# A change to a kernel

A Trainium2 kernel in raw Bass. Each change is traced through the code before it is run; then its result is given, and at the end why.

## The inputs

From the reference program:

~~~python
kernel_name = 'mk_conv_attn_hybrid_d2_conv_nhwc128_r2_4745e6'
~~~

The reference program's inputs, by name, type and shape:

~~~text
x: float32 [8, 32, 32, 64]
L0_conv_kernel: float32 [3, 3, 64, 64]
L0_conv_bias: float32 [64]
L0_conv_offset_w: float32 [3, 3, 64, 18]
L0_conv_offset_b: float32 [18]
L1_attn_Wq: float32 [64, 64]
L1_attn_bq: float32 [64]
L1_attn_Wk: float32 [64, 64]
L1_attn_bk: float32 [64]
L1_attn_Wv: float32 [64, 64]
L1_attn_bv: float32 [64]
L1_ffn_gate_w: float32 [32, 64]
L1_ffn_gate_b: float32 [32]
L1_ffn_weight1: float32 [32, 65, 256]
L1_ffn_weight2: float32 [32, 257, 64]
~~~

## The kernel

This version passes the check below. Parts that the changes do not touch are left out, as marked.

~~~python
from contextlib import ExitStack
import numpy as np
import concourse.bass as bass
from concourse import mybir
F32 = mybir.dt.float32
BF16 = mybir.dt.bfloat16
I32 = mybir.dt.int32
ALU = mybir.AluOpType
ACT = mybir.ActivationFunctionType
AX = mybir.AxisListType
B, H, W, C = 8, 32, 32, 64
T = H * W
P = 128
NT = T // P
BR = P // W
K = 3
NCH = NT + 1
HALO = 3
PR = 38
OCH = 2 * K * K
HB = 512
E, HID, TOP = 32, 256, 8
GI = P // E
NG = B // GI
LIMIT = 2.0
# ... lines 26 to 31 stand in the diff
PIECES = T // PW
REACH = 5
WQ, WK, WV = 0, P, 2 * P
VW = C + 1
WCOLS = WV + 2 * VW
def constants():
    p = np.arange(P)
    r, w = p // W, p % W
    ident = np.eye(P)
# ... lines 41 to 44 left out
    half = np.full((P, NT), -0.5)
# ... lines 46 to 55 left out
    at, cols = {"early": sum(parts[n].shape[1] for n in ("ident", "same", "diff", "half"))}, 0
    for n, a in parts.items():
        at[n] = (cols, cols + a.shape[1])
# ... lines 59 to 64 left out
def build(nc, dram, out):
    table, at = constants()
    x_blk = dram["x"].rearrange("b (t r) w c -> b (r w) t c", r=BR)
    near = nc.dram_tensor("near", (B, PIECES, K * K, KINDS * PW), F32, kind="Internal").ap()
    images = nc.dram_tensor("images", (B, C, T), F32, kind="Internal").ap()
    shifts = nc.dram_tensor("shifts", (B, P, 2 * P), F32, kind="Internal").ap()
    with ExitStack() as ctx:
        def sb(name, shape, dt=F32):
            return ctx.enter_context(nc.sbuf_tensor(name, shape, dt))
        def sem(name):
            return ctx.enter_context(nc.semaphore(name))
        const = sb("const", [P, table.shape[1]])
        def cst(name):
            return const[:, at[name][0]:at[name][1]]
        tok = sb("tok", [P, B, NT, C])
        wrow = sb("wrow", [P, 2, WCOLS])
        gate = sb("gate", [P, E + 1])
        s_past = sem("s_past")
        psum = ctx.enter_context(nc.psum_tensor("psum", [P, 8, HB], F32))
        ln2 = sb("ln2", [P, B, NT, C])
        logit_rows = sb("logits", [P, NG, T])
        logits = [logit_rows[:, g, :] for g in range(NG)]
        pm = sb("pm", [P, NG, T])
        with ExitStack() as conv:
            def csb(name, shape, dt=F32):
                return conv.enter_context(nc.sbuf_tensor(name, shape, dt))
            def csem(name):
                return conv.enter_context(nc.semaphore(name))
            img = csb("img", [P, 2, PR, W])
            flag = csb("flag", [1, 1], I32)
            kern = csb("kern", [P, K, K * C])
# ... lines 96 to 112 stand in the diff
        self.near, self.images, self.shifts, self.x_blk, self.s_past = near, images, shifts, x_blk, s_past
# ... lines 114 to 117 left out
        self.tents = sb("tents", [P, 2, KINDS * PW])
# ... lines 119 to 121 left out
        self.mx = sb("mx", [P, B + 1])
# ... lines 123 to 151 left out
    def tents_kept(self, eng, b):
        eng.wait_ge(self.s_near, 16 * 8 * (b + 1))
# ... lines 154 to 163 left out
        src = self.psum[C * h:C * h + C, self.bank(b), :].rearrange("c (q n) -> c q n", n=P)
# ... lines 165 to 200 left out
        pool.tensor_tensor(gs[:, 4:5], gs[:, 3:4], self.cst("half")[0:C, 0:1], ALU.pow).then_inc(self.s["rstd"], 1)
# ... lines 202 to 204 left out
        img, ow_pair, ow_last = self.img, self.ow_pair, self.ow_last
# ... lines 206 to 253 left out
    def largest_in_row(self, pe):
        pe.wait_ge(self.s["m1"], 1)
        pe.transpose(self.psum[0:1, 0, 0:P], self.mx[:, B:B + 1], self.cst("ident")).then_inc(self.s["m2"], 1)
    def largest_shift(self, dve):
        dve.wait_ge(self.s["m2"], 1)
        dve.tensor_reduce(self.mrow[:, 0:1], self.psum[0:1, 0, 0:P].rearrange("p (j c) -> p j c", c=32)[:, :, 0:K * K],
                          AX.XY, ALU.max).then_inc(self.s["m3"], 1)
# ... lines 261 to 267 stand in the diff
    KX = K * W
    NG4 = B * PIECES
    STG, RING, ZRING = 3, 4, 3
    RROWS = RING * BR
    DIAG = (RROWS + 1) * W
    WN = K * REACH * RROWS * W
    with ExitStack() as ctx:
        def sb(name, shape, dt=F32):
            return ctx.enter_context(nc.sbuf_tensor(name, shape, dt))
        def sem(name):
            return ctx.enter_context(nc.semaphore(name))
        stage = sb("stage", [P, STG, K, KINDS, PW])
        wring = sb("wring", [P, WN + DIAG])
        zring = sb("zring", [P, ZRING, BR, K * C])
        conv_sb = sb("conv_sb", [P, 2 * HB])
        exact = sb("exact", [P, 3, P], BF16)
        norm_tmp = sb("norm_tmp", [P, 2, NT, C])
        norm = Norm(sb, sem, cst, "an", norm_tmp, s_past)
        norm2 = Norm(sb, sem, cst, "rn", norm_tmp, s_past)
        u = sb("u", [P, 2, NT, C])
        keys = sb("keys", [P, HB])
# ... lines 289 to 293 left out
        prob = sb("prob", [P, 2, T])
        pT = sb("pT", [P, DEEP, T])
        oT = sb("oT", [P, HB])
# ... lines 297 to 308 left out
        late = (kern[:, :, :].rearrange("p a b -> p (a b)"), kbias[:, :], wrow[:, :, :].rearrange("p a b -> p (a b)"),
                gate[:, :])
        s_ones, s_exact, s_less, s_amm, s_asb = (sem(f"c_{n}") for n in ("ones", "exact", "less", "amm", "asb"))
# ... lines 312 to 318 stand in the diff
        slow_x = flat_stage[:, 0:XN]
        xpart = slow_x.rearrange("p (t x k q) -> p t x k q", t=NT, x=K, k=K)
        wt = zring.rearrange("p s r f -> p (s r f)")[:, 0:K * P].rearrange("p (x q) -> p x q", x=K)
# ... lines 322 to 326 left out
        pieces = [(slice(0, 2), slice(c, c + 1)) for c in range(NCH)]
        pieces += [(slice(2, 3), slice(c, min(c + 2, NCH))) for c in range(0, NCH, 2)]
        NP = len(pieces)
        def alone(a):
            return isinstance(a, int) and a == B - 1
# ... lines 332 to 457 left out
        def stands(at, name, n):
            return at.get(name, -1) == n
# ... lines 460 to 480 left out
        def load_flag(eng):
            return eng.value_load(flag[0:1, 0:1], min_val=0, max_val=1)
        def alive(b):
            return not isinstance(b, int) or 0 <= b < B
# ... lines 485 to 487 left out
        def image(a):
            return a % B
# ... lines 490 to 499 left out
        def pool_norm(pool, a, before):
            pool.wait_ge(s["ln2"], before)
            norm.gpsimd(pool, tok[:, image(a)], u[:, a % 2, :, 1:], a, s["ln"], s["pv"],
                        ONE + max(a - 1, 0) * (NT // 2), 1)
        def pool_norm2(pool, a, before):
# ... lines 505 to 514 stand in the diff
            dx = stage[0:KX, q % STG, :, 0, :]
            if step == 0:
                act.wait_ge(s_stage[q % STG], K * 16 * (q // STG + 1))
                act.activation(dx, dx, ACT.Abs, bias=cst("negx")[0:KX, 0:1]).then_inc(f["abs"], 1)
# ... lines 519 to 570 left out
        def act_turn(act, b):
            at, late, past = turn_tables(ACT_TURN, ACT_LAST, ACT_LATE, b)
            for n in range(at["n"]):
# ... lines 574 to 595 left out
                if b == B and stands(at, "choice", n):
                    choice.exponentials(act)
        def dve_attention(dve, a, n, at):
            if stands(at, "sum", n):
# ... lines 600 to 612 stand in the diff
                dve.tensor_copy(asked[:, 1, :], psum[:, 1, :]).then_inc(s["k_sb"], 1)
            t = which(at, "max", n)
            if t is not None:
                dve.wait_ge(s["sc"], ONE + a * NT + t + 1)
                dve.tensor_reduce(negmax[:, t:t + 1], wide(t, a), AX.XY, ALU.max, negate=True).then_inc(s["mx"], 1)
            if stands(at, "share", n):
                weighted = psum[:, 6:8, 0:NT // 2 * VW].rearrange("p k (i f) -> p k i f", f=VW)
                share = rsum[:, :].rearrange("p (k i) -> p k i", k=2)
# ... lines 621 to 623 left out
                dve.tensor_tensor(att[:, :, :].rearrange("p (k i) f -> p k i f", k=2), weighted[:, :, :, 0:C],
                                  share.unsqueeze(3).to_broadcast([P, 2, NT // 2, C]), ALU.mult).then_inc(s["at"], 1)
            if stands(at, "x2", n):
                dve.wait_ge(s["at"], ONE + a + 1)
                dve.tensor_tensor(tok[:, image(a)], tok[:, image(a)], att[:, :, :], ALU.add).then_inc(s["x2"], 1)
# ... lines 629 to 641 stand in the diff
            rows = wring[0:KX, 0:WN].rearrange("p (k d r) -> p k d r", k=K, d=REACH)
            place = slice(q % RING * PW, (q % RING + 1) * PW)
# ... lines 644 to 650 left out
        def dve_turn(dve, b):
# ... lines 652 to 838 left out
        def pe_turn(pe, b):
            touched = set()
            at, late, past = turn_tables(PE_TURN, PE_LAST, PE_LATE, b)
            for n in range(at["n"]):
# ... lines 843 to 861 left out
                if stands(at, "back", n) and alive(b - 1):
                    conv_back(pe, b - 1)
                if alive(b - 2):
# ... lines 865 to 876 stand in the diff
            sync.wait_ge(s_again, 16 * (B + 1))
            for b in range(B):
                sync.wait_ge(s["g_x1"], ONE + b)
                sync.dma_start(prep.rows(0), images[b].rearrange("c (h w) -> c h w", w=W)).then_inc(s["g_img"], 16)
# ... lines 881 to 886 stand in the diff
                pool.wait_ge(s["g_offs"], ONE + b + 1)
# ... lines 888 to 896 left out
        def act_again(act):
# ... lines 898 to 929 left out
        def dve_again(dve):
# ... lines 931 to 964 left out
                    dve_attention(dve, a, n, DVE_TURN)
# ... lines 966 to 971 stand in the diff
                pe.wait_ge(s["g_img"], ONE + b * 48 + 48)
# ... lines 973 to 1002 left out
                for q in range(4):
                    ins = pe.transpose(psum[:, 3, q * P:(q + 1) * P], conv_sb[:, q * P:(q + 1) * P], ident)
                ins.then_inc(s["g_xo"], 1)
            pe.wait_ge(s["g_x1"], ONE + B)
# ... lines 1007 to 1015 stand in the diff
                again(eng)
        with nc.Block() as block:
            @block.sync
            def _(sync):
                for b in range(2):
                    prep.load(sync, b)
                for name, dst in zip(late_names, late):
                    sync.dma_start(dst, dram[name]).then_inc(s_late, 16)
                for b in range(2, B):
                    prep.load(sync, b)
                for x in starts[0::3]:
                    sync.sem_inc(x, ONE)
                prep.second_half(sync, 0)
                prep.second_half(sync, 1)
                for q in range(NG4 + 4 * PIECES):
                    b, p = divmod(q, PIECES)
                    if p == 0 and b < B:
                        prep.keep_tents(sync, b)
                    if q < NG4:
                        load_piece(sync, q)
                    if p == 4 and 1 <= b and b + 1 < B:
                        prep.second_half(sync, b + 1)
# ... lines 1038 to 1044 stand in the diff
                pool.wait_ge(prep.s["pad0"], 1)
                pool.memset(u[:, :, :, 0:1], 1.0).then_inc(s_ones, 1)
                for x in starts[1::3]:
                    pool.sem_inc(x, ONE)
                pool.wait_ge(s_ones, 1)
# ... lines 1050 to 1058 stand in the diff
                act.dma_start(const[:, early:], dram["const"][:, early:]).then_inc(s_rest, 16)
                for name, dst in zip(soon_names, soon):
                    act.dma_start(dst, dram[name]).then_inc(s_rest, 16)
                act.wait_ge(prep.s["pad0"], 1)
                for b in range(2):
                    prep.keep_raw(act, b, 0)
                act.wait_ge(s_rest, 16 * (1 + len(soon)))
                act.wait_ge(s_late, 16 * len(late))
                prep.leave(act, 0)
                for step in range(2):
                    prep.tent(act, 0, step)
                for q in range(2):
                    keep_rows(act, q)
                for q in range(3):
                    column_tents(act, q, 0)
# ... lines 1074 to 1082 stand in the diff
                    dve.sem_inc(x, ONE)
                dve.wait_ge(prep.s["pad0"], 1)
                for b in range(2):
                    prep.keep_raw(dve, b, 1)
                    prep.statistics(dve, b)
                    prep.scales(dve, b)
                dve.wait_ge(s_rest, 16 * (1 + len(soon)))
                dve.tensor_copy(exact[:, 0, :], ident).then_inc(s_exact, 1)
                dve.tensor_copy(exact[:, 1, :], mask).then_inc(s_exact, 1)
                dve.memset(exact[:, 2, :], NEG).then_inc(s_exact, 1)
                dve.wait_ge(s_late, 16 * len(late))
                dve.tensor_tensor(wrow[:, 0, :], wrow[:, 0, :], wrow[:, 1, :], ALU.subtract).then_inc(s_less, 1)
                prep.distances(dve, 0)
# ... lines 1096 to 1104 stand in the diff
                prep.to_channels(pe, 0)
                prep.group_sums(pe, 0)
                prep.to_channels(pe, 1)
                pe.wait_ge(s_rest, 16 * (1 + len(soon)))
                pe.wait_ge(s_late, 16 * len(late))
                prep.group_sums(pe, 1)
                pe.wait_ge(prep.s["gcp"], 1)
                prep.offsets(pe, 0)
                pe.wait_ge(s_exact, 3)
                pe.wait_ge(s_ones, 1)
                pe.wait_ge(prep.s["off_sb"], 1)
                for q in range(2):
                    if q > 0:
                        pe.wait_ge(f["z_sb"], q)
                    mix_rows(pe, q)
                pe.wait_ge(s_less, 1)
# ... lines 1121 to 1129 stand in the diff
        self.small = sb(tag + "_small", [P, 3, NT])
        self.half = cst("half")
        self.s_past = s_past
        (self.s_sum, self.s_mean, self.s_xc, self.s_sq, self.s_var, self.s_eps,
         self.s_rstd) = (sem(f"{tag}_{n}") for n in ("sum", "mean", "xc", "sq", "var", "eps", "rstd"))
    def sums(self, dve, src, b):
        small = self.small
        dve.tensor_reduce(small[:, 0, :], src, AX.X, ALU.add).then_inc(self.s_sum, 1)
        dve.wait_ge(self.s_sum, b + 1)
        dve.tensor_scalar(small[:, 0, :], small[:, 0, :], -1.0 / C, None, ALU.mult).then_inc(self.s_mean, 1)
    def squares(self, dve, b):
# ... lines 1141 to 1146 stand in the diff
            return x.unsqueeze(2).to_broadcast([P, NT, n])
        pool.wait_ge(self.s_mean, b + 1)
        pool.wait_ge(done, ONE + b)
        pool.sem_inc(self.s_past, 1)
        pool.tensor_tensor(xc, src, spread(small[:, 0, :]), ALU.add).then_inc(self.s_xc, 1)
# ... lines 1152 to 1156 left out
        pool.wait_ge(self.s_eps, b + 1)
        pool.tensor_tensor(small[:, 2, :], small[:, 2, :], self.half, ALU.pow).then_inc(self.s_rstd, 1)
        pool.wait_ge(self.s_rstd, b + 1)
        pool.wait_ge(free, uses)
        pool.tensor_tensor(dst, xc[:, :, skip:], spread(small[:, 2, :], C - skip), ALU.mult).then_inc(done, 1)
# ... lines 1162 to 1364 stand in the diff
    kp = np.zeros((P, K, K * C), np.float32)
    for k, half in ((0, 0), (1, C), (2, 0)):
# ... lines 1367 to 1373 left out
    kbias = np.tile(f["L0_conv_bias"], 2).reshape(P, 1)
    lower = np.concatenate([f["L0_conv_bias"], np.zeros(C, np.float32)]).reshape(P, 1)
    wrow = np.zeros((P, 2, WCOLS), np.float32)
    for at, w, bias in ((WQ, f["L1_attn_Wq"], f["L1_attn_bq"]), (WK, f["L1_attn_Wk"], f["L1_attn_bk"])):
# ... lines 1378 to 1383 left out
    for h in range(2):
        cols = slice(WV + VW * h, WV + VW * h + C)
        wrow[C * h, 0, cols] = f["L1_attn_bv"]
        wrow[C * h, 0, WV + VW * h + C] = 1.0
        wrow[C * h + 1:C * h + C, 0, cols] = f["L1_attn_Wv"][1:]
# ... lines 1389 to 1400 stand in the diff
        "ow_pair": ow[0:2].reshape(P, K, 32),
# ... lines 1402 to 1407 left out
        "gate": np.concatenate([np.tile(f["L1_ffn_gate_w"].T, (2, 1)),
                                np.tile(f["L1_ffn_gate_b"], P // E)[:, None]], 1),
# ... lines 1410 to 1416 stand in the diff
    from concourse.bass_utils import run_bass_kernel_spmd
    nc = bacc.Bacc("TRN2", target_bir_lowering=False, num_devices=1)
    arrays = {f"in_{k}": np.ascontiguousarray(v) for k, v in lay_out(inputs).items()}
    dram = {k[3:]: nc.dram_tensor(k, a.shape, F32, kind="ExternalInput").ap() for k, a in arrays.items()}
# ... lines 1421 to 1423 left out
~~~

## The check

Each version is built for the chip and then run in the instruction-level simulator with its race detector on. The run must end, and the outputs must be finite and agree with the reference within bounds. A version can fail by a data race, a semaphore race, a deadlock, NaN or inf, wrong values, a read of memory that it has not written, or a refusal by the build. The simulator fills memory that was never written with NaN and refuses most reads of bytes that still belong to an earlier tile.

## Change 1, to the kernel above

~~~diff
--- before.py
+++ after.py
@@ -26,6 +26,7 @@
 WIN = 2 * BR
 GN_EPS, LN_EPS = 1e-5, 1e-5
 NEG = -2.0 ** 43
+LOWEST = -2.0 ** 127
 ONE = 1
 KINDS = 6
 PW = BR * W
@@ -96,17 +97,7 @@
             kbias = csb("kbias", [P, 2])
             prep = Offsets(csb, csem, cst, psum, tok, img, flag, near, images, shifts, x_blk, s_past)
             convolve_and_attend(nc, dram, cst, const, at, psum, tok, x_blk, prep, near, images, shifts, img, flag, kern,
-                                kbias, wrow, gate, ln2, logits, pm, s_past)
-        w1 = sb("w1", [C + 1, E, HID])
-        w2 = sb("w2", [P, 2, E, C])
-        b2 = sb("b2", [P, E * E // P, C])
-        pick = sb("pick", [P, NG, P + E - P // E])
-        s_w = sem("s_w")
-        lhs = sb("lhs", [C + 1, E, E])
-        route(nc, dram, cst, psum, ln2, logits, pm, lhs, w1, w2, b2, pick, s_w, s_past)
-        expert_out = sb("expert_out", [P, NG, GI, C])
-        mlp(nc, cst, psum, w1, w2, b2, pick, s_w, lhs, expert_out)
-        combine(nc, psum, tok, pm, expert_out, out)
+                                kbias, wrow, gate, ln2, logits, pm, s_past, out)
 class Offsets:
     def __init__(self, sb, sem, cst, psum, tok, img, flag, near, images, shifts, x_blk, s_past):
         self.cst, self.psum, self.tok, self.img, self.flag = cst, psum, tok, img, flag
@@ -261,7 +252,7 @@
         dve.wait_ge(self.s["m3"], 1)
         dve.tensor_scalar(self.flag[:, :], self.mrow[:, 0:1], LIMIT, None, ALU.is_ge).then_inc(self.s["m4"], 1)
 def convolve_and_attend(nc, dram, cst, const, at, psum, tok, x_blk, prep, near, images, shifts, img, flag, kern, kbias, wrow,
-                        gate, ln2, logits, pm, s_past):
+                        gate, ln2, logits, pm, s_past, out):
     ident, mask, fold = cst("ident"), cst("mask"), cst("fold")
     DEEP = 4
     XN = NT * K * K * W
@@ -312,7 +303,11 @@
         f = {n: sem("f_" + n) for n in "img abs tx w_ok z_mm z_sb mm conv_ok xo".split()}
         s_stage = [sem(f"f_stage{n}") for n in range(STG)]
         flat_stage = stage.rearrange("p s k n q -> p (s k n q)")
-        choice = Choice(sb, sem, "r0", logits[0], pm[:, 0, :], [flat_stage[:, n * T:(n + 1) * T] for n in range(3)])
+        flat_zring = zring.rearrange("p s r f -> p (s r f)")
+        flat_img = img.rearrange("p n r w -> p (n r w)")
+        choice = Choice(sb, sem, "r0", logits[0], pm[:, 0, :], [flat_zring[:, n * T:(n + 1) * T] for n in range(2)])
+        choice1 = Choice(sb, sem, "r1", logits[1], pm[:, 1, :], [flat_img[:, n * T:(n + 1) * T] for n in range(2)])
+        norm_late = conv_sb.rearrange("p (n t c) -> p n t c", n=2, t=NT)
         kp = flat_stage[:, XN:XN + K * K * C].rearrange("p (k f) -> p k f", k=K)
         off = prob[:, 0, 0:NT * OCH].rearrange("p (t o) -> p t o", t=NT)
         mix = wring[:, 0:K * NCH * K * C].rearrange("p (k c f) -> p k c f", k=K, c=NCH)
@@ -505,10 +500,12 @@
             pool.wait_ge(s["ln"], before)
             norm2.gpsimd(pool, tok[:, image(a)], ln2[:, image(a)], a, s["ln2"], s["xt2"], ONE + a)
         def pool_turn(pool, b):
-            if alive(b - 1):
+            if alive(b - 1) and b < B:
                 pool_norm(pool, b - 1, ONE + max(b - 2, 0))
-            if alive(b - 2):
-                pool_norm2(pool, b - 2, ONE + min(b, B))
+            if b == B:
+                norm.root(pool, B - 1)
+            if alive(b - 2) and b <= B:
+                pool_norm2(pool, b - 2, ONE + min(b, B - 1))
             if alive(b) and alive(b + 2):
                 prep.normalise(pool, b + 2)
         def column_tents(act, q, step):
@@ -600,13 +597,18 @@
                 dve.wait_ge(s["x1"], ONE + a + 1)
                 dve.sem_inc(s_past, 1)
                 norm.sums(dve, tok[:, image(a)], a)
-            if stands(at, "squares", n):
+                if alone(a):
+                    norm.vector(dve, norm_late, tok[:, image(a)], u[:, a % 2, :, 1:], a, s["ln"], s["pv"],
+                                ONE + (a - 1) * (NT // 2), 1)
+            if stands(at, "squares", n) and not alone(a):
                 norm.squares(dve, a)
             if stands(at, "sum2", n):
                 dve.wait_ge(s["x2"], ONE + a + 1)
                 dve.sem_inc(s_past, 1)
                 norm2.sums(dve, tok[:, image(a)], a)
-            if stands(at, "squares2", n):
+                if alone(a):
+                    norm2.vector(dve, norm_late, tok[:, image(a)], ln2[:, image(a)], a, s["ln2"], s["xt2"], ONE + a)
+            if stands(at, "squares2", n) and not alone(a):
                 norm2.squares(dve, a)
             if stands(at, "query", n):
                 dve.wait_ge(s["qk"], ONE + a + 1)
@@ -629,13 +631,14 @@
         def dve_choice(dve, step, run=0):
             if step == 0:
                 dve.wait_ge(s["lg_sb"], ONE + run * B + GI)
-                choice.largest(dve)
+                dve.wait_ge(f["mm"], 2 * PIECES * B)
+                choice.largest(dve, run)
             if step == 1:
-                choice.probabilities(dve, run)
+                choice.mark(dve, run)
             if step == 2:
-                choice.top_values(dve, run)
+                choice.taken(dve, run)
             if step == 3:
-                choice.mark(dve, run)
+                choice.share(dve, run)
             if step == 4:
                 choice.keep(dve, run)
         def weights(dve, q, ky):
@@ -865,12 +868,16 @@
                     pe_attention(pe, b - 2, n + past, late)
                 if alive(b - 1):
                     pe_attention(pe, b - 1, n, at)
+        def load_experts(sync):
+            for name, dst in (("w1", w1), ("w2", w2), ("b2", b2), ("pick", pick)):
+                sync.dma_start(dst, dram[name]).then_inc(s_w, 16)
         def fast_path_over(eng):
             eng.wait_ge(s["lg_sb"], ONE + B)
             eng.wait_ge(s["ln2"], ONE + B)
             eng.wait_ge(choice.s_tk, 1)
         def sync_again(sync):
             fast_path_over(sync)
+            sync.wait_ge(s_w, 16 * 4)
             for b in range(B):
                 sync.dma_start(tok[:, b, :, :], x_blk[b]).then_inc(s_again, 16)
             sync.dma_start(kp, dram["kp"]).then_inc(s_again, 16)
@@ -881,6 +888,9 @@
                 sync.dma_start(img[C:P, 0, HALO - 1:HALO - 1 + H, :],
                                images[b].rearrange("c (h w) -> c h w", w=W)).then_inc(s["g_img"], 16)
                 sync.dma_start(prep.offT[:, :, :], shifts[b].rearrange("p (h q) -> p h q", h=2)).then_inc(s["g_img"], 16)
+            sync.wait_ge(s["lg_sb"], ONE + 2 * B)
+            sync.wait_ge(choice.s_tk, 2)
+            load_experts(sync)
         def pool_again(pool):
             fast_path_over(pool)
             with pool.Fori(0, B) as b:
@@ -966,6 +976,8 @@
             for step in range(5):
                 dve_choice(dve, step, 1)
             dve.wait_ge(choice.s_tk, 2)
+            dve.wait_ge(s["lg_sb"], ONE + 2 * B)
+            dve.wait_ge(s_w, 2 * 16 * 4)
         def pe_again(pe):
             fast_path_over(pe)
             with pe.Fori(0, B) as b:
@@ -1007,9 +1019,168 @@
             for a in range(B, 2 * B):
                 for n in range(2 * PE_TURN["n"]):
                     pe_attention(pe, a, n, PE_TURN)
-        def unless_near(eng, again):
+            pe.wait_ge(s_w, 2 * 16 * 4)
+            pe.wait_ge(choice.s_tk, 2)
+        STRIPS = P // E
+        NI = E // STRIPS
+        w1 = wring[0:C + 1, 0:E * HID].rearrange("p (e f) -> p e f", e=E)
+        w2 = flat_stage[:, 0:2 * E * C].rearrange("p (f e c) -> p f e c", f=2, e=E)
+        b2 = flat_stage[:, 2 * E * C:2 * E * C + 2 * C]
+        pick = flat_stage[:, 2 * E * C + 2 * C:2 * E * C + 2 * C + NG * 2 * P].rearrange("p (g i q) -> p g i q", g=NG, i=2)
+        flat_pT = pT.rearrange("p d t -> p (d t)")
+        takenT = flat_pT[:, 0:NG * T].rearrange("p (g t q) -> p g t q", g=NG, t=NT)
+        h_sb = flat_pT[:, NG * T:NG * T + NI * HID].rearrange("p (i f) -> p i f", i=NI)
+        hT = prob.rearrange("p n t -> p (n t)").rearrange("p (i f q) -> p i f q", i=NI, f=2)
+        lhs = prep.tents.rearrange("p h n -> p (h n)")[0:C + 1, 0:E * E + 2 * E]
+        pooled = oT[:, 0:NG * C]
+        outs = keys[:, 0:2 * C].rearrange("p (i c) -> p i c", i=2)
+        rows_out = keys[:, 2 * C:4 * C].rearrange("p (g c) -> p g c", g=NG)
+        BLOCK = 4 * E + 2 * STRIPS
+        s_w = sem("s_w")
+        r = {n: sem("r_" + n) for n in "tt tT tV po pS pt pA pV h gelu t hT o out moved rows y xA xD stA stS pad".split()}
+        layer1 = psum[:, 0:4, :].rearrange("p a q -> p (a q)").rearrange("p (i q) -> p i q", i=NI)
+        ON_ACT, ON_DVE = (2, 3, 6, 7), (0, 1, 4, 5)
+        out_tok = out.rearrange("b (t r) w c -> (r w) b t c", r=BR)
+        def expert_columns(i2, part, width):
+            return lhs[part, i2 * 4 * STRIPS * E:i2 * 4 * STRIPS * E + 4 * BLOCK].rearrange(
+                "c (i s) -> c i s", s=BLOCK)[:, :, 0:STRIPS * E].rearrange("c i (j k) -> c i j k", k=E)[:, :, :, width]
+        def pooled_columns(g, i2):
+            return (expert_columns(i2, slice(0, C), slice(GI * g, GI * g + GI)),
+                    psum[0:C, 6 + g, 0:P].rearrange("c (u i j) -> c i j u", u=GI, i=NI)[:, 4 * i2:4 * i2 + 4, :, :])
+        def pool_tail(pool):
+            prep.tents_kept(pool, B - 1)
+            pool.memset(lhs, 0.0).then_inc(r["pad"], 1)
+            pool.wait_ge(r["pad"], 1)
+            for i2 in range(2):
+                pool.memset(expert_columns(i2, slice(C, C + 1), slice(0, B)), 1.0).then_inc(r["pad"], 1)
+                pool.wait_ge(r["pad"], 2 + i2)
+        def dve_tail(dve):
+            dve.wait_ge(s["lg_sb"], ONE + B)
+            choice1.largest(dve)
+            choice1.mark(dve)
+            choice1.taken(dve)
+            choice1.share(dve)
+            choice1.keep(dve)
+            dve.wait_ge(r["tt"], 4)
+            dve.tensor_copy(takenT[:, 1, 4:NT, :].rearrange("p t q -> p (t q)"), psum[:, 3, :]).then_inc(r["tV"], 1)
+            dve.wait_ge(r["pad"], 3)
+            dve.wait_ge(r["pt"], NG)
+            for i2 in range(2):
+                dst, src = pooled_columns(NG - 1, i2)
+                dve.tensor_copy(dst, src).then_inc(r["pV"], 1)
+            for n in range(NI // 2):
+                dve.wait_ge(r["t"], n + 1)
+                dve.tensor_copy(hT[:, 2 * n:2 * n + 2].rearrange("p i f q -> p (i f q)"), psum[:, 4 + n, :]
+                                ).then_inc(r["hT"], 1)
+            dve.wait_ge(r["o"], 1)
+            dve.wait_ge(s_w, 16 * 4)
+            dve.tensor_tensor(outs.rearrange("p i c -> p (i c)"), psum[:, 0, 0:2 * C], b2, ALU.add).then_inc(r["out"], 1)
+            dve.wait_ge(r["moved"], 1)
+            dve.tensor_copy(rows_out.rearrange("p g c -> p (g c)"), psum[:, 1, 0:NG * C]).then_inc(r["rows"], 1)
+            for b in ON_DVE:
+                dve.wait_ge(r["y"], b // GI + 1)
+                x = tok[:, b].rearrange("p t c -> p (t c)")
+                dve.tensor_tensor(x, psum[:, b, :], x, ALU.add).then_inc(r["xD"], 1)
+        def act_tail(act):
+            choice1.exponentials(act)
+            act.wait_ge(r["pad"], 3)
+            for g in range(NG):
+                for half in range(2 - g):
+                    act.wait_ge(r["tt"], 2 * g + half + 1)
+                    act.activation(takenT[:, g, 4 * half:4 * half + 4, :].rearrange("p t q -> p (t q)"),
+                                   psum[:, 2 * g + half, :], ACT.Copy).then_inc(r["tT"], 1)
+                act.wait_ge(r["po"], g + 1)
+                act.activation(pooled[:, g * C:(g + 1) * C], psum[:, 4 + g, 0:C], ACT.Copy).then_inc(r["pS"], 1)
+                for i2 in range(2 if g == 0 else 0):
+                    act.wait_ge(r["pt"], 1)
+                    dst, src = pooled_columns(0, i2)
+                    act.activation(dst, src, ACT.Copy).then_inc(r["pA"], 1)
+            for n in range(NI // 2):
+                act.wait_ge(r["h"], n + 1)
+                act.activation(h_sb[:, 2 * n:2 * n + 2, :], layer1[:, 2 * n:2 * n + 2, :], ACT.Gelu).then_inc(r["gelu"], 1)
+            for k, b in enumerate(ON_ACT):
+                act.wait_ge(r["y"], b // GI + 1)
+                act.activation(tok[:, b].rearrange("p t c -> p (t c)"), psum[:, b, :], ACT.Copy).then_inc(r["xA"], 1)
+                if k % 2 == 1:
+                    for m in (k - 1, k):
+                        act.wait_ge(r["xA"], m + 1)
+                        act.dma_start(out_tok[:, ON_ACT[m]], tok[:, ON_ACT[m]]).then_inc(r["stA"], 16)
+            act.wait_ge(r["stA"], 16 * len(ON_ACT))
+        def sync_tail(sync):
+            for k, b in enumerate(ON_DVE):
+                sync.wait_ge(r["xD"], k + 1)
+                sync.dma_start(out_tok[:, b], tok[:, b]).then_inc(r["stS"], 16)
+            sync.wait_ge(r["stS"], 16 * len(ON_DVE))
+        def hidden_turned(pe, n):
+            pe.wait_ge(r["gelu"], n + 1)
+            for i in (2 * n, 2 * n + 1):
+                for f in range(2):
+                    m = 2 * i + f
+                    ins = pe.transpose(psum[:, 4 + m // 4, m % 4 * P:(m % 4 + 1) * P], h_sb[:, i, f * P:(f + 1) * P], ident)
+            ins.then_inc(r["t"], 1)
+        def tokens_ahead(pe, b):
+            pe.matmul(psum[:, b, :], ident, tok[:, b].rearrange("p t c -> p (t c)"), start=True, stop=False,
+                      skip_group_check=True)
+        def pe_tail(pe):
+            pe.wait_ge(s["lg_sb"], ONE + B)
+            for g in range(NG):
+                pe.wait_ge((choice, choice1)[g].s_tk, 1)
+                for t in range(NT):
+                    ins = pe.transpose(psum[:, 2 * g + t // 4, t % 4 * P:(t % 4 + 1) * P], pm[:, g, t * P:(t + 1) * P], ident)
+                    if t % 4 == 3:
+                        ins.then_inc(r["tt"], 1)
+                pe.wait_ge(r["tT"], 2 + g)
+                if g == 1:
+                    pe.wait_ge(r["tV"], 1)
+                for t in range(NT):
+                    for k in range(GI):
+                        ins = pe.matmul(psum[E * k:E * k + E, 4 + g, 0:C], takenT[:, g, t, E * k:E * k + E],
+                                        ln2[:, g * GI + k, t, :], start=(t == 0), stop=(t == NT - 1))
+                ins.then_inc(r["po"], 1)
+                pe.wait_ge(r["pS"], g + 1)
+                pe.transpose(psum[0:C, 6 + g, 0:P], pooled[:, g * C:(g + 1) * C], ident).then_inc(r["pt"], 1)
+            pe.wait_ge(s_w, 16 * 4)
+            pe.wait_ge(r["pA"], 2)
+            pe.wait_ge(r["pV"], 2)
+            for i in range(NI):
+                for j in range(STRIPS):
+                    e = STRIPS * i + j
+                    ins = pe.matmul(layer1[E * j:E * j + E, i, :], lhs[:, E * e:E * e + E], w1[:, e, :], start=True, stop=True)
+                if i % 2 == 1:
+                    ins.then_inc(r["h"], 1)
+                if i % 2 == 1 and i > 2:
+                    hidden_turned(pe, i // 2 - 1)
+            hidden_turned(pe, NI // 2 - 1)
+            tokens_ahead(pe, 2)
+            tokens_ahead(pe, 3)
+            for i in range(NI):
+                if i % 2 == 0:
+                    pe.wait_ge(r["hT"], i // 2 + 1)
+                for f in range(2):
+                    for j in range(STRIPS):
+                        ins = pe.matmul(psum[E * j:E * j + E, 0, i // 4 * C:(i // 4 + 1) * C], hT[:, i, f, E * j:E * j + E],
+                                        w2[:, f, STRIPS * i + j, :], start=(i % 4 == 0 and f == 0), stop=(i % 4 == 3 and f == 1))
+            ins.then_inc(r["o"], 1)
+            tokens_ahead(pe, 6)
+            tokens_ahead(pe, 7)
+            pe.wait_ge(r["out"], 1)
+            for g in range(NG):
+                for i2 in range(2):
+                    ins = pe.matmul(psum[:, 1, g * C:(g + 1) * C], pick[:, g, i2, :], outs[:, i2, :],
+                                    start=(i2 == 0), stop=(i2 == 1))
+            ins.then_inc(r["moved"], 1)
+            pe.wait_ge(r["rows"], 1)
+            for g in range(NG):
+                for t in range(NT):
+                    for k in range(GI):
+                        b = g * GI + k
+                        ins = pe.matmul(psum[:, b, t * C:(t + 1) * C], pm[E * k:E * k + E, g, t * P:(t + 1) * P],
+                                        rows_out[E * k:E * k + E, g, :], start=(b in ON_DVE), stop=True, skip_group_check=True)
+                ins.then_inc(r["y"], 1)
+        def flag_set(eng):
             eng.wait_ge(prep.s["m4"], 1)
-            large = load_flag(eng)
+            return load_flag(eng)
+        def unless_near(eng, large, again):
             with eng.If(large < 1):
                 eng.nop()
             with eng.Else():
@@ -1038,7 +1209,11 @@
                 for n in range(2):
                     sync.wait_ge(prep.s_img[n], 16 * (B // 2))
                     sync.wait_ge(prep.s_shift[n], 16 * (B // 2))
-                unless_near(sync, sync_again)
+                sync.wait_ge(f["mm"], 2 * PIECES * B)
+                sync.wait_ge(f["w_ok"], K * NG4)
+                load_experts(sync)
+                unless_near(sync, flag_set(sync), sync_again)
+                sync_tail(sync)
             @block.gpsimd
             def _(pool):
                 pool.memset(img[:, :, :, :], 0.0).then_inc(prep.s["pad0"], 1)
@@ -1050,9 +1225,11 @@
                 pool.wait_ge(s_const, 16)
                 for b in range(2):
                     prep.normalise(pool, b)
-                for b in range(B + 2):
+                for b in range(B + 1):
                     pool_turn(pool, b)
-                unless_near(pool, pool_again)
+                pool_tail(pool)
+                norm2.root(pool, B - 1)
+                unless_near(pool, flag_set(pool), pool_again)
             @block.scalar
             def _(act):
                 act.dma_start(const[:, 0:early], dram["const"][:, 0:early]).then_inc(s_const, 16)
@@ -1074,9 +1251,12 @@
                     column_tents(act, q, 1)
                 act.wait_ge(s_amm, 1)
                 act.activation(wA[:, :], psum[:, 4, 0:P], ACT.Copy, scale=scale).then_inc(s_asb, 1)
-                for b in range(B + 1):
+                for b in range(B):
                     act_turn(act, b)
-                unless_near(act, act_again)
+                large = flag_set(act)
+                act_turn(act, B)
+                unless_near(act, large, act_again)
+                act_tail(act)
             @block.vector
             def _(dve):
                 for x in starts[2::3]:
@@ -1096,9 +1276,12 @@
                 for q in range(2):
                     for ky in range(K):
                         weights(dve, q, ky)
-                for b in range(B + 1):
+                for b in range(B):
                     dve_turn(dve, b)
-                unless_near(dve, dve_again)
+                large = flag_set(dve)
+                dve_turn(dve, B)
+                unless_near(dve, large, dve_again)
+                dve_tail(dve)
             @block.tensor
             def _(pe):
                 pe.wait_ge(s_const, 16)
@@ -1121,9 +1304,12 @@
                 pe.matmul(psum[:, 4, 0:P], wrow[0:C, 0, WQ:WQ + P], wrow[0:C, 0, WK:WK + P],
                           start=True, stop=True).then_inc(s_amm, 1)
                 pe.wait_ge(s_asb, 1)
-                for b in range(B + 1):
+                for b in range(B):
                     pe_turn(pe, b)
-                unless_near(pe, pe_again)
+                large = flag_set(pe)
+                pe_turn(pe, B)
+                unless_near(pe, large, pe_again)
+                pe_tail(pe)
 class Norm:
     def __init__(self, sb, sem, cst, tag, tmp, s_past):
         self.tmp = tmp
@@ -1141,6 +1327,24 @@
         small = self.small
         dve.wait_ge(self.s_sq, b + 1)
         dve.tensor_reduce(small[:, 1, :], self.tmp[:, 1], AX.X, ALU.add).then_inc(self.s_var, 1)
+    def vector(self, dve, tmp, src, dst, b, done, free, uses, skip=0):
+        xc, sq, small = tmp[:, 0], tmp[:, 1], self.small
+        def spread(x, n=C):
+            return x.unsqueeze(2).to_broadcast([P, NT, n])
+        dve.wait_ge(self.s_mean, b + 1)
+        dve.tensor_tensor(xc, src, spread(small[:, 0, :]), ALU.add).then_inc(self.s_xc, 1)
+        dve.wait_ge(self.s_xc, b + 1)
+        dve.tensor_tensor(sq, xc, xc, ALU.mult).then_inc(self.s_sq, 1)
+        dve.wait_ge(self.s_sq, b + 1)
+        dve.tensor_reduce(small[:, 1, :], sq, AX.X, ALU.add).then_inc(self.s_var, 1)
+        dve.wait_ge(self.s_var, b + 1)
+        dve.tensor_scalar(small[:, 2, :], small[:, 1, :], 1.0 / C, LN_EPS, ALU.mult, ALU.add).then_inc(self.s_eps, 1)
+        dve.wait_ge(self.s_rstd, b + 1)
+        dve.wait_ge(free, uses)
+        dve.tensor_tensor(dst, xc[:, :, skip:], spread(small[:, 2, :], C - skip), ALU.mult).then_inc(done, 1)
+    def root(self, pool, b):
+        pool.wait_ge(self.s_eps, b + 1)
+        pool.tensor_tensor(self.small[:, 2, :], self.small[:, 2, :], self.half, ALU.pow).then_inc(self.s_rstd, 1)
     def gpsimd(self, pool, src, dst, b, done, free, uses, skip=0):
         xc, sq, small = self.tmp[:, 0], self.tmp[:, 1], self.small
         def spread(x, n=C):
@@ -1162,203 +1366,32 @@
 class Choice:
     def __init__(self, sb, sem, tag, logits, pm, work):
         self.logits, self.pm = logits, pm
-        self.ex, self.pr, self.left = work
+        self.ex, self.left = work
         self.nmx, self.tsum, self.top = (sb(tag + "_nmx", [P, 1]), sb(tag + "_tsum", [P, 2]),
                                          sb(tag + "_top", [P, TOP]))
-        (self.s_mx, self.s_ex, self.s_rc, self.s_pr, self.s_top, self.s_rep,
-         self.s_tk) = (sem(f"{tag}_{n}") for n in ("mx", "ex", "rc", "pr", "top", "rep", "tk"))
-    def largest(self, dve):
-        dve.tensor_reduce(self.nmx[:, :], self.logits, AX.X, ALU.max, negate=True).then_inc(self.s_mx, 1)
+        (self.s_top, self.s_mx, self.s_ex, self.s_rep, self.s_flag, self.s_rc,
+         self.s_tk) = (sem(f"{tag}_{n}") for n in ("top", "mx", "ex", "rep", "flag", "rc", "tk"))
+    def largest(self, dve, run=0):
+        dve.max(self.top[:, :], self.logits).then_inc(self.s_top, 1)
+        dve.wait_ge(self.s_top, run + 1)
+        dve.tensor_scalar(self.nmx[:, :], self.top[:, 0:1], -1.0, None, ALU.mult).then_inc(self.s_mx, 1)
     def exponentials(self, act, run=0):
         act.wait_ge(self.s_mx, run + 1)
         act.activation(self.ex, self.logits, ACT.Exp, bias=self.nmx[:, 0:1],
                        accum_out=self.tsum[:, 0:1]).then_inc(self.s_ex, 1)
-    def probabilities(self, dve, run=0):
+    def mark(self, dve, run=0):
+        dve.match_replace(self.left, self.top[:, :], self.logits, LOWEST).then_inc(self.s_rep, 1)
+    def taken(self, dve, run=0):
+        dve.wait_ge(self.s_rep, run + 1)
+        dve.tensor_scalar(self.left, self.left, LOWEST / 2, None, ALU.is_lt).then_inc(self.s_flag, 1)
+    def share(self, dve, run=0):
         dve.wait_ge(self.s_ex, run + 1)
         dve.reciprocal(self.tsum[:, 1:2], self.tsum[:, 0:1]).then_inc(self.s_rc, 1)
+    def keep(self, dve, run=0):
         dve.wait_ge(self.s_rc, run + 1)
-        dve.tensor_scalar(self.pr, self.ex, self.tsum[:, 1:2], None, ALU.mult).then_inc(self.s_pr, 1)
-    def top_values(self, dve, run=0):
-        dve.wait_ge(self.s_pr, run + 1)
-        dve.max(self.top[:, :], self.pr).then_inc(self.s_top, 1)
-    def mark(self, dve, run=0):
-        dve.wait_ge(self.s_top, run + 1)
-        dve.match_replace(self.left, self.top[:, :], self.pr, -1.0).then_inc(self.s_rep, 1)
-    def keep(self, dve, run=0):
-        dve.wait_ge(self.s_rep, run + 1)
-        dve.scalar_tensor_tensor(self.pm, self.left, 0.0, self.pr, ALU.is_lt, ALU.mult).then_inc(self.s_tk, 1)
-def route(nc, dram, cst, psum, ln2, logits, pm, lhs, w1, w2, b2, pick, s_w, s_past):
-    ident = cst("ident")
-    with ExitStack() as ctx:
-        def sb(name, shape, dt=F32):
-            return ctx.enter_context(nc.sbuf_tensor(name, shape, dt))
-        def sem(name):
-            return ctx.enter_context(nc.semaphore(name))
-        work = sb("work", [P, 3, T])
-        choice = Choice(sb, sem, "r1", logits[1], pm[:, 1, :], [work[:, n, :] for n in range(3)])
-        takenT = sb("takenT", [P, NG, NT, P])
-        s = {n: sem("r_" + n) for n in "pad tt tT po pT".split()}
-        with nc.Block() as block:
-            @block.sync
-            def _(sync):
-                sync.dma_start(w1[:, :, :], dram["w1"]).then_inc(s_w, 16)
-                sync.dma_start(w2[:, :, :, :], dram["w2"]).then_inc(s_w, 16)
-                sync.dma_start(b2[:, :, :], dram["b2"]).then_inc(s_w, 16)
-                sync.dma_start(pick[:, :, :], dram["pick"]).then_inc(s_w, 16)
-            @block.gpsimd
-            def _(pool):
-                pool.memset(lhs[0:C, :, :], 0.0).then_inc(s["pad"], 1)
-                pool.wait_ge(s["pad"], 1)
-                pool.memset(lhs[C:C + 1, :, :], 1.0).then_inc(s["pad"], 1)
-                pool.wait_ge(s["pad"], 2)
-            @block.vector
-            def _(dve):
-                choice.largest(dve)
-                choice.probabilities(dve)
-                choice.top_values(dve)
-                choice.mark(dve)
-                choice.keep(dve)
-                dve.wait_ge(choice.s_tk, 1)
-            @block.scalar
-            def _(act):
-                choice.exponentials(act)
-                act.wait_ge(s["pad"], 2)
-                for g in range(NG):
-                    act.wait_ge(s["tt"], g + 1)
-                    act.activation(takenT[:, g].rearrange("p a q -> p (a q)"),
-                                   psum[:, 2 * g:2 * g + 2, :].rearrange("p a q -> p (a q)"),
-                                   ACT.Copy).then_inc(s["tT"], 1)
-                    act.wait_ge(s["po"], g + 1)
-                    for h in range(2):
-                        act.activation(lhs[0:C, :, g * GI + h:(g + 1) * GI:2].rearrange("c e q -> c q e"),
-                                       psum[C * h:C * h + C, 4 + g, 0:GI // 2 * E]
-                                       .rearrange("c (q e) -> c q e", e=E), ACT.Copy).then_inc(s["pT"], 1)
-                act.wait_ge(s["pT"], 2 * NG)
-            @block.tensor
-            def _(pe):
-                for g in range(NG):
-                    if g == 1:
-                        pe.wait_ge(choice.s_tk, 1)
-                    for t in range(NT):
-                        ins = pe.transpose(psum[:, 2 * g + t // 4, (t % 4) * P:(t % 4 + 1) * P],
-                                           pm[:, g, t * P:(t + 1) * P], ident)
-                    ins.then_inc(s["tt"], 1)
-                    pe.wait_ge(s["tT"], g + 1)
-                    for q in range(GI // 2):
-                        for t in range(NT):
-                            for h in range(2):
-                                u = 2 * q + h
-                                ins = pe.matmul(psum[C * h:C * h + C, 4 + g, E * q:E * q + E],
-                                                ln2[:, g * GI + u, t, :], takenT[:, g, t, E * u:E * u + E],
-                                                start=(t == 0), stop=(t == NT - 1))
-                    ins.then_inc(s["po"], 1)
-def mlp(nc, cst, psum, w1, w2, b2, pick, s_w, lhs, expert_out):
-    ident = cst("ident")
-    QN = P // E
-    NI = E // QN
-    with ExitStack() as ctx:
-        def sb(name, shape, dt=F32):
-            return ctx.enter_context(nc.sbuf_tensor(name, shape, dt))
-        def sem(name):
-            return ctx.enter_context(nc.semaphore(name))
-        h = sb("h", [P, NI, HID])
-        hT = sb("hT", [P, NI, 2, P])
-        outs = sb("outs", [P, NI, C])
-        s = {n: sem("e_" + n) for n in "h gelu t hT o out moved zero kept".split()}
-        layer1 = psum[:, 0:4, :].rearrange("p a q -> p (a q)").rearrange("p (i q) -> p i q", i=NI)
-        with nc.Block() as block:
-            @block.tensor
-            def _(pe):
-                pe.wait_ge(s_w, 16 * 4)
-                for i in range(NI):
-                    for j in range(QN):
-                        e = QN * i + j
-                        ins = pe.matmul(layer1[E * j:E * j + E, i, :], lhs[:, e, :], w1[:, e, :],
-                                        start=True, stop=True)
-                    ins.then_inc(s["h"], 1)
-                for i in range(NI):
-                    pe.wait_ge(s["gelu"], i // 2 + 1)
-                    for f in range(2):
-                        n = 2 * i + f
-                        ins = pe.transpose(psum[:, 4 + n // 4, (n % 4) * P:(n % 4 + 1) * P],
-                                           h[:, i, f * P:(f + 1) * P], ident)
-                    ins.then_inc(s["t"], 1)
-                for i in range(NI):
-                    if i % 2 == 0:
-                        pe.wait_ge(s["hT"], i // 2 + 1)
-                    for f in range(2):
-                        for j in range(QN):
-                            ins = pe.matmul(psum[E * j:E * j + E, 0, i * C:(i + 1) * C],
-                                            hT[:, i, f, E * j:E * j + E], w2[:, f, QN * i + j, :],
-                                            start=(f == 0), stop=(f == 1))
-                ins.then_inc(s["o"], 1)
-                pe.wait_ge(s["out"], 1)
-                for g in range(NG):
-                    for i in range(NI):
-                        first = (NI - 1 - i) * QN
-                        ins = pe.matmul(psum[:, 1, g * C:(g + 1) * C], pick[:, g, first:first + P], outs[:, i, :],
-                                        start=(i == 0), stop=(i == NI - 1))
-                ins.then_inc(s["moved"], 1)
-            @block.scalar
-            def _(act):
-                for n in range(NI // 2):
-                    act.wait_ge(s["h"], 2 * n + 2)
-                    act.activation(h[:, 2 * n:2 * n + 2, :], layer1[:, 2 * n:2 * n + 2, :],
-                                   ACT.Gelu).then_inc(s["gelu"], 1)
-            @block.vector
-            def _(dve):
-                for n in range(NI // 2):
-                    dve.wait_ge(s["t"], 2 * n + 2)
-                    dve.tensor_copy(hT[:, 2 * n:2 * n + 2].rearrange("p i f q -> p (i f q)"),
-                                    psum[:, 4 + n, :]).then_inc(s["hT"], 1)
-                dve.wait_ge(s["o"], 1)
-                dve.tensor_tensor(outs.rearrange("p i f -> p (i f)"), psum[:, 0, :],
-                                  b2.rearrange("p i f -> p (i f)"), ALU.add).then_inc(s["out"], 1)
-                dve.wait_ge(s["moved"], 1)
-                dve.wait_ge(s["zero"], 1)
-                for u in range(GI):
-                    rows = slice(E * u, E * u + E)
-                    dve.tensor_copy(expert_out[rows, :, u, :],
-                                    psum[rows, 1, 0:NG * C].rearrange("p (g f) -> p g f", g=NG)).then_inc(s["kept"], 1)
-                dve.wait_ge(s["kept"], GI)
-            @block.gpsimd
-            def _(pool):
-                pool.memset(expert_out[:, :, :, :], 0.0).then_inc(s["zero"], 1)
-def combine(nc, psum, tok, pm, expert_out, out):
-    pieces = [(g, h) for g in range(NG) for h in range(NT // 2)]
-    out_tok = out.rearrange("b (t r) w c -> (r w) b t c", r=BR)
-    with ExitStack() as ctx:
-        def sem(name):
-            return ctx.enter_context(nc.semaphore(name))
-        s = {n: sem("f_" + n) for n in "y x st_sync st_act".split()}
-        def store(eng, odd, done):
-            for n, (g, h) in enumerate(pieces):
-                images, t = slice(g * GI, (g + 1) * GI), 2 * h + odd
-                eng.wait_ge(s["x"], n + 1)
-                eng.dma_start(out_tok[:, images, t, :], tok[:, images, t, :]).then_inc(done, 16)
-            eng.wait_ge(done, 16 * len(pieces))
-        with nc.Block() as block:
-            @block.tensor
-            def _(pe):
-                for n, (g, h) in enumerate(pieces):
-                    for t in (2 * h, 2 * h + 1):
-                        ins = pe.matmul(psum[:, n, t % 2 * GI * C:(t % 2 + 1) * GI * C],
-                                        pm[:, g, t * P:(t + 1) * P], expert_out[:, g].rearrange("p u f -> p (u f)"),
-                                        start=True, stop=True)
-                    ins.then_inc(s["y"], 1)
-            @block.vector
-            def _(dve):
-                for n, (g, h) in enumerate(pieces):
-                    x = tok[:, g * GI:(g + 1) * GI, 2 * h:2 * h + 2, :]
-                    dve.wait_ge(s["y"], n + 1)
-                    dve.tensor_tensor(x, psum[:, n, :].rearrange("p (t u f) -> p u t f", t=2, u=GI), x,
-                                      ALU.add).then_inc(s["x"], 1)
-            @block.sync
-            def _(sync):
-                store(sync, 0, s["st_sync"])
-            @block.scalar
-            def _(act):
-                store(act, 1, s["st_act"])
+        dve.wait_ge(self.s_flag, run + 1)
+        dve.scalar_tensor_tensor(self.pm, self.ex, self.tsum[:, 1:2], self.left, ALU.mult, ALU.mult
+                                 ).then_inc(self.s_tk, 1)
 def lay_out(inputs):
     f = {k: np.asarray(v) for k, v in inputs.items()}
     taps = f["L0_conv_kernel"].reshape(K * K, C, C)
@@ -1389,12 +1422,13 @@
         wrow[C * h + 1:C * h + C, 1, cols] = f["L1_attn_Wv"][0]
     w2 = f["L1_ffn_weight2"]
     strips = P // E
-    shift = E - strips
-    pick = np.zeros((P, NG, P + shift), np.float32)
-    for g in range(NG):
-        for u in range(GI):
-            for j in range(strips):
-                pick[E * j + g * GI + u, g, E * u + j + shift] = 1.0
+    pick = np.zeros((P, NG, 2, P), np.float32)
+    b2 = np.zeros((P, 2, C), np.float32)
+    for e in range(E):
+        i2, i4, j = e // (4 * strips), e // strips % 4, e % strips
+        for b in range(B):
+            pick[E * j + B * i4 + b, b // GI, i2, E * (b % GI) + e] = 1.0
+            b2[E * j + B * i4 + b, i2] = w2[e, HID]
     return {
         "x": f["x"],
         "const": constants()[0],
@@ -1410,7 +1444,7 @@
         "w1": np.ascontiguousarray(f["L1_ffn_weight1"].transpose(1, 0, 2)),
         "w2": np.ascontiguousarray(w2[:, :HID].reshape(E, 2, P, C).transpose(2, 1, 0, 3)),
         "pick": pick,
-        "b2": np.repeat(w2[:, HID].reshape(E * E // P, P // E, C).transpose(1, 0, 2), E, 0),
+        "b2": b2.reshape(P, 2 * C),
     }
 def kernel(**inputs):
     import concourse.bacc as bacc
~~~

### Trace

1. The diff by hunk.
- `LOWEST` is added, and `out` is passed down. The old `route`, `mlp` and `combine` with their blocks go.
- `choice` work moves to `flat_zring`. `choice1` sits in `flat_img`, and `norm_late` in `conv_sb`.
- `pool_turn`: image 7 loses its Pool norms and `norm.root` enters. The DVE gains `norm.vector` and `norm2.vector`.
- `dve_choice` steps are reordered, with a wait on `f["mm"]`.
- `load_experts` is on sync, `s_w` counts 64 or 128, and the slow path gains waits.
- Tails for five engines are added, on banks 0-7 and `r_*` semaphores. The flag is read before turn B.
- `Choice` ranks logits. `pick` and `b2` are rebuilt on the host.

2. Do the views fit?
- `wring` has 3\*5\*16\*32 + 17\*32 = 8224 words; `w1` needs 8192.
- `stage` has 6912; `w2` 4096, `b2` 128 and `pick` 512 end at 4736.
- `pT` has 4096 = 2048 + 2048. `prob` has 2048, which is `hT`.
- `tents` has 1536; `lhs` needs 1088, and `expert_columns` reaches 512 + 544 = 1056.
- `zring` has 2304 and `img` 2432 against 2048. `conv_sb` has 1024, exactly 2\*8\*64.
All fit, and the old separate tensors are gone.

3. The packing. `BLOCK` is 136, so expert 4i+j (i4 = i mod 4) and image b land at column 128i + 32j + 8·i4 + b. For e=0 that is b; for i=3, j=2 it is 448+24+b; for i=7, j=3 it is 512+408+96+b = 896+96+24+b. The other columns are zero in every row, the bias row included, so their layer-1 rows are zero and gelu keeps zero. Summing i4 = 0..3 into one 64-column slice therefore gives disjoint rows 32j + 8·i4 + b. The host `pick[E*j + B*i4 + b, b//GI, i2, E*(b%GI)+e]` and `b2` use the same row. Then `rows_out[E*k+e, g]` meets `pm[E*k..]`. The arithmetic agrees.

4. PSUM groups. In layer 2, start is set at i=0 and i=4, f=0, per quadrant j. The Trainium skill's PSUM page says `first_mm` clears bits, not data, over bank and quadrants. At i=4 the slice 0:64 is already complete, so it survives. `tokens_ahead(2)` writes all 512 columns with start, and the eight later matmuls with start False add. No other start touches banks 2, 3, 6, 7 in between. Banks 0, 1, 4, 5 use start with one matmul per slice, and the DVE adds tok. Correct.

5. Bank timing in the tail. g=0 transposes fill banks 0 and 1, and ACT reads each after `tt` 1 and 2. PE waits `tT` 2 and pools into bank 4; `pS` 1, then bank 6. g=1 fills banks 2 and 3, ACT takes bank 2 at `tt` 3 and DVE bank 3 at `tt` 4. PE waits `tT` 3 and `tV` 1, then uses banks 5 and 7. Layer 1 waits `pA` 2 and `pV` 2. `hidden_turned(0)` runs at i=3 into bank 4, whose ACT read ended by `pS` 1. Gelu of bank n waits `h` n+1 while PE writes the next bank. The output matmuls wait `hT` up to 4, so gelu is over before bank 0 is rewritten and the hT copies are over before banks 6 and 7 are. Bank 1 waits `out`, and final banks 0 and 1 wait `out` and `rows`. ACT touches 2, 3, 6, 7 and DVE 0, 1, 4, 5. No collision is found.

6. Could the tail hang? ACT g=0 needs `tt`, `pad` 3 and `choice1.s_mx`; DVE gives `s_mx` before waiting on PE. PE g=1 needs `choice1.s_tk`, which needs `s_ex` from ACT's first tail instruction. Pool gives `pad` before `norm2.root`, and its wait is only on stored tents. No cycle.

7. `norm.vector` for image 7. It uses `conv_sb` after `x1` reaches ONE+8, so PE's matmuls out of `conv_sb` are over. It needs `s_rstd` 8 from `norm.root`, which Pool reaches at b=8; at b=7 Pool waited `ln` at ONE+7, its own last increment. So the DVE increment of `ln` cannot precede Pool's. Pool's `pool_norm2(6)` now waits ONE+min(8,7) = 8, already met, so no circle forms.

8. `norm2.vector` writes `small[:, 2, :]` on DVE for image 7. Can Pool's last multiply for image 6 still read it? The direct waits before that write are DVE's own. The order would come through `x2`, `at` and PE's work on image 7 standing behind PE's transposes of image 6, which wait for `ln2`. `pe_attention(pe, b - 2, ...)` stands before `pe_attention(pe, b - 1, ...)` in a slot, but the tables are left out. Open, with a plausible order. The `ln2` increment of image 7 needs `xt2` at ONE+7, so that count is in order.

9. `choice`: `largest` waits `f["mm"]` at 128 before zring is taken. `left` is written after `s_top`, flagged after `s_rep`, and kept after `s_flag` and `s_rc`. Ranking logits picks the same eight as ranking exponentials; -2^127 is below the threshold -2^126 and no sane logit is. The final product is ex\*(1/sum)\*flag, as before.

10. `choice1` overwrites `img`. Do image DMAs still read it? Sync waits `s_img`, `dve_tail` does not. PE must have image 7's second half before its offsets, and lg_sb at ONE+B lies far behind that; the `Offsets` lines are left out, so whether PE's wait is `s_img` is not shown.

11. `load_experts` follows `f["mm"]` 128 and `w_ok` 192, so reads of `wring` and `stage` are over. In the slow path sync first waits `s_w` 64, reloads, and DVE and PE wait 128. `tents` is guarded by `tents_kept(B-1)`.

12. The flag read before turn B needs `m4` from an earlier turn; offsets of image 7 are ready well before, since `prep.normalise` runs two images ahead. The placing is left out.

13. Weighing: packing, groups, banks and counts close on printed lines. The riskiest access is `choice1.left` in `img`, followed by DVE's `small[:, 2, :]`; for the first, `dve.wait_ge(s["lg_sb"], ONE + B)` is the closing line. No printed line shows a fault, so a pass is forecast, with a data race as the alternative.

Verdict before the run: it passes the check (chance of passing: 66 in 100).

### Result

The version passed the check.

## Why change 1 passed

A near version failed with a data race:

~~~text
PsumBankConflict: PSUM bank conflict (core 0): DVE READ(psum) and the earlier Activation READ(psum) both use PSUM bank 6, partitions 0-31, and nothing orders them: the earlier instruction is Activation instruction #452 and engine DVE is only synchronized with Activation instructions through #451.
Prior Instruction I-2981 : ACT Activation wait:S[r_pt]>=1 out=[dt.float32@tents_set:[[1536, 64], [136, 4], [32, 4], [1, 4]]] in=[dt.float32@psum_set+3072:[[4096, 64], [1, 16], [32, 4]], 0, 1, 0] func=ActivationFunctionType.Copy  update:S[r_pA]++1
[cut]
~~~

From that version to this one:

~~~diff
--- before.py
+++ after.py
@@ -1045,5 +1045,5 @@
             return lhs[part, i2 * 4 * STRIPS * E:i2 * 4 * STRIPS * E + 4 * BLOCK].rearrange(
                 "c (i s) -> c i s", s=BLOCK)[:, :, 0:STRIPS * E].rearrange("c i (j k) -> c i j k", k=E)[:, :, :, width]
-        def pooled_columns(eng_op, g, i2):
+        def pooled_columns(g, i2):
             return (expert_columns(i2, slice(0, C), slice(GI * g, GI * g + GI)),
                     psum[0:C, 6 + g, 0:P].rearrange("c (u i j) -> c i j u", u=GI, i=NI)[:, 4 * i2:4 * i2 + 4, :, :])
@@ -1065,7 +1065,7 @@
             dve.tensor_copy(takenT[:, 1, 4:NT, :].rearrange("p t q -> p (t q)"), psum[:, 3, :]).then_inc(r["tV"], 1)
             dve.wait_ge(r["pad"], 3)
-            for g in range(NG):
-                dve.wait_ge(r["pt"], g + 1)
-                dst, src = pooled_columns(dve, g, 1)
+            dve.wait_ge(r["pt"], NG)
+            for i2 in range(2):
+                dst, src = pooled_columns(NG - 1, i2)
                 dve.tensor_copy(dst, src).then_inc(r["pV"], 1)
             for n in range(NI // 2):
@@ -1092,7 +1092,8 @@
                 act.wait_ge(r["po"], g + 1)
                 act.activation(pooled[:, g * C:(g + 1) * C], psum[:, 4 + g, 0:C], ACT.Copy).then_inc(r["pS"], 1)
-                act.wait_ge(r["pt"], g + 1)
-                dst, src = pooled_columns(act, g, 0)
-                act.activation(dst, src, ACT.Copy).then_inc(r["pA"], 1)
+                for i2 in range(2 if g == 0 else 0):
+                    act.wait_ge(r["pt"], 1)
+                    dst, src = pooled_columns(0, i2)
+                    act.activation(dst, src, ACT.Copy).then_inc(r["pA"], 1)
             for n in range(NI // 2):
                 act.wait_ge(r["h"], n + 1)
@@ -1140,6 +1141,6 @@
                 pe.transpose(psum[0:C, 6 + g, 0:P], pooled[:, g * C:(g + 1) * C], ident).then_inc(r["pt"], 1)
             pe.wait_ge(s_w, 16 * 4)
-            pe.wait_ge(r["pA"], NG)
-            pe.wait_ge(r["pV"], NG)
+            pe.wait_ge(r["pA"], 2)
+            pe.wait_ge(r["pV"], 2)
             for i in range(NI):
                 for j in range(STRIPS):
~~~

The easy break is the turned pooled features in banks 6 and 7, which two engines copy into `lhs`. In the near version ACT took `pooled_columns(act, g, 0)` and DVE `pooled_columns(dve, g, 1)`. Both were released by the same `r["pt"]` count, and both read bank `6 + g` on partitions 0 to 63.

The message names the ACT side: `wait:S[r_pt]>=1`, `psum_set+3072`, and 3072/512 is bank 6. The DVE side is likely its g = 0 copy. Disjoint columns do not help. By the Trainium skill's PSUM page, two engines on one bank and quadrant collide, reads against reads included.

This version splits by bank. ACT copies both halves of bank 6 (`range(2 if g == 0 else 0)`). DVE copies both halves of bank 7 after `dve.wait_ge(r["pt"], NG)`, with `pooled_columns(NG - 1, i2)`.

PE's later transposes into banks 6 and 7 stand behind `pe.wait_ge(r["pA"], 2)` and `pe.wait_ge(r["pV"], 2)`. Since NG is 8 // 4 = 2, those counts are unchanged. DVE's next read of bank 6, an `hT` copy, waits for `r["t"]` 3, behind those waits.

On a chip. No chip run of this version is shown, and a pass in the simulator leaves that open.

The trace in hindsight. The forecast was right, but no step looks at the split that decides the near version. Step 5 follows PE into banks 6 and 7 and cites `pA` 2 and `pV` 2, yet never says which engine copies which bank; its "No collision is found" skips that pair.

Step 6 is false in "its wait is only on stored tents": `pool_tail` also waits for `r["pad"]` at 1, 2 and 3, all Pool's own increments, so there is still no cycle.

Step 13 calls `lg_sb` "the closing line" for `img`, though step 10 left that open. Steps 8, 10 and 12, and step 7's words on `conv_sb`, rest on left-out lines. The pass shows no race reported there in the run; it does not show which line orders them.

To carry over. When a change lets ACT and DVE share the evacuation of PSUM, list for each released copy its engine, bank and partitions; a split by columns within one bank and quadrant needs an order between the two, even when both only read.
